# Start-up scale factors: row sums moved to the Scalar engine, and cross-partition maxima moved from GPSIMD all-reduces to TensorE transposes

A Trainium2 kernel in raw Bass, reviewed for correctness before it was run.

## The reference

~~~python
import numpy as np
import jax
import jax.numpy as jnp
def _softmax(x, axis=-1):
    return jax.nn.softmax(x, axis=axis)
def _gelu(x):
    return jax.nn.gelu(x, approximate=True)
def _silu(x):
    return jax.nn.silu(x)
def _sigmoid(x):
    return jax.nn.sigmoid(x)
def _layernorm(x, axis=-1, eps=1e-05):
    m = jnp.mean(x, axis=axis, keepdims=True)
    v = jnp.var(x, axis=axis, keepdims=True)
    return (x - m) / jnp.sqrt(v + eps)
def _scatter_add(tgt, idx, src, axis=0):
    return tgt.at[idx].add(src)
def _segment_sum(src, seg, n):
    return jax.ops.segment_sum(src, seg, n)
kernel_name = 'mk_seq_postln_d1_jaxref_r4_864b27'
def setup_inputs(seed: int=0):
    np.random.seed(seed)
    _w = jnp.asarray
    def _L0_attn_setup():
        import jax, jax.numpy as jnp
        import numpy as np
        B, L, DM = (4, 512, 256)
        key = jax.random.key(seed)
        ks = jax.random.split(key, 13)
        n = lambda k, shape, s=1.0: jax.random.normal(k, shape, dtype=jnp.float32) * s
        W_SCALE = 0.02
        K_SCALE = 0.02
        return {'u': n(ks[0], (B, L, DM)), 'Wq': n(ks[1], (DM, DM), W_SCALE), 'bq': n(ks[2], (DM,), W_SCALE), 'Wk': n(ks[3], (DM, DM), W_SCALE), 'bk': n(ks[4], (DM,), W_SCALE), 'Wv': n(ks[5], (DM, DM), W_SCALE), 'bv': n(ks[6], (DM,), W_SCALE), 'k_kernel': n(ks[7], (DM, L), K_SCALE), 'k_D': n(ks[8], (DM,)), 'ssm_kernel': n(ks[9], (DM, L), K_SCALE), 'D': n(ks[10], (DM,)), 'Wo': n(ks[11], (DM, DM), W_SCALE), 'bo': n(ks[12], (DM,), W_SCALE)}
    _L0_attn_in = _L0_attn_setup()
    def _L0_ffn_setup():
        import jax, jax.numpy as jnp
        import numpy as np
        import math
        BETA = 0.9
        THRESHOLD = 1.0
        NUM_STEPS = 5
        ALPHA = 2.0
        @jax.custom_vjp
        def spike_fn(u):
            return (u > 0).astype(u.dtype)
        def _spike_fwd(u):
            return (spike_fn(u), u)
        def _spike_bwd(u, g):
            s = jnp.pi / 2.0 * ALPHA * u
            return (g * (ALPHA / 2.0) / (1.0 + s * s),)
        spike_fn.defvjp(_spike_fwd, _spike_bwd)
        key = jax.random.key(seed)
        k1, k2, k3 = jax.random.split(key, 3)
        n_embd = 256
        x = jax.random.normal(k1, (4, 512, n_embd), dtype=jnp.float32)
        W_fc = jax.random.normal(k2, (4 * n_embd, n_embd), dtype=jnp.float32) / math.sqrt(n_embd)
        W_proj = jax.random.normal(k3, (n_embd, 4 * n_embd), dtype=jnp.float32) / math.sqrt(4 * n_embd)
        return {'x': x, 'W_fc': W_fc, 'W_proj': W_proj}
    _L0_ffn_in = _L0_ffn_setup()
    _d = {'L0_attn_u': _L0_attn_in['u'], 'L0_attn_Wq': _L0_attn_in['Wq'], 'L0_attn_bq': _L0_attn_in['bq'], 'L0_attn_Wk': _L0_attn_in['Wk'], 'L0_attn_bk': _L0_attn_in['bk'], 'L0_attn_Wv': _L0_attn_in['Wv'], 'L0_attn_bv': _L0_attn_in['bv'], 'L0_attn_k_kernel': _L0_attn_in['k_kernel'], 'L0_attn_k_D': _L0_attn_in['k_D'], 'L0_attn_ssm_kernel': _L0_attn_in['ssm_kernel'], 'L0_attn_D': _L0_attn_in['D'], 'L0_attn_Wo': _L0_attn_in['Wo'], 'L0_attn_bo': _L0_attn_in['bo'], 'L0_ffn_W_fc': _L0_ffn_in['W_fc'], 'L0_ffn_W_proj': _L0_ffn_in['W_proj']}
    _x0 = _d['L0_attn_u']
    _d['L0_attn_u'] = jax.random.normal(jax.random.fold_in(jax.random.key(seed), 1), (16, 512, 256), dtype=_x0.dtype)
    del _x0
    return _d
def reference(L0_attn_u, L0_attn_Wq, L0_attn_bq, L0_attn_Wk, L0_attn_bk, L0_attn_Wv, L0_attn_bv, L0_attn_k_kernel, L0_attn_k_D, L0_attn_ssm_kernel, L0_attn_D, L0_attn_Wo, L0_attn_bo, L0_ffn_W_fc, L0_ffn_W_proj):
    def _L0_attn_ref(u, Wq, bq, Wk, bk, Wv, bv, k_kernel, k_D, ssm_kernel, D, Wo, bo):
        import jax, jax.numpy as jnp
        import numpy as np
        B, L, DM = (4, 512, 256)
        Lseq = u.shape[1]
        fft_size = 2 * Lseq
        q = jnp.einsum('blh,dh->bdl', u, Wq) + bq[None, :, None]
        k = jnp.einsum('blh,dh->bdl', u, Wk) + bk[None, :, None]
        v = jnp.einsum('blh,dh->bdl', u, Wv) + bv[None, :, None]
        k_kernel_f = jnp.fft.rfft(k_kernel, n=fft_size)
        k_f = jnp.fft.rfft(k, n=fft_size)
        shift_k = jnp.fft.irfft(k_kernel_f[None] * k_f, n=fft_size)[..., :Lseq]
        k = shift_k + k_D[None, :, None] * k
        kv = k * v
        kv_f = jnp.fft.rfft(kv, n=fft_size)
        ssm_kernel_f = jnp.fft.rfft(ssm_kernel, n=fft_size)
        y = jnp.fft.irfft(kv_f * ssm_kernel_f[None], n=fft_size)[..., :Lseq]
        y = y + kv * D[None, :, None]
        y = y * q
        y = jnp.swapaxes(y, 1, 2)
        return jnp.einsum('blh,oh->blo', y, Wo) + bo
    def _L0_ffn_ref(x, W_fc, W_proj):
        import jax, jax.numpy as jnp
        import numpy as np
        import math
        BETA = 0.9
        THRESHOLD = 1.0
        NUM_STEPS = 5
        ALPHA = 2.0
        @jax.custom_vjp
        def spike_fn(u):
            return (u > 0).astype(u.dtype)
        def _spike_fwd(u):
            return (spike_fn(u), u)
        def _spike_bwd(u, g):
            s = jnp.pi / 2.0 * ALPHA * u
            return (g * (ALPHA / 2.0) / (1.0 + s * s),)
        spike_fn.defvjp(_spike_fwd, _spike_bwd)
        h = jnp.square(jax.nn.relu(jnp.einsum('bsd,fd->bsf', x, W_fc)))
        y = jnp.einsum('bsf,df->bsd', h, W_proj)
        def step(mem, _):
            reset = jax.lax.stop_gradient(spike_fn(mem - THRESHOLD))
            mem_new = BETA * mem + y - reset * THRESHOLD
            spk = spike_fn(mem_new - THRESHOLD)
            return (mem_new, spk)
        mem0 = jnp.zeros_like(y)
        _, spks = jax.lax.scan(step, mem0, None, length=NUM_STEPS)
        return jnp.sum(spks, axis=0) / NUM_STEPS
    x = L0_attn_u
    x = _layernorm(x + _L0_attn_ref(x, L0_attn_Wq, L0_attn_bq, L0_attn_Wk, L0_attn_bk, L0_attn_Wv, L0_attn_bv, L0_attn_k_kernel, L0_attn_k_D, L0_attn_ssm_kernel, L0_attn_D, L0_attn_Wo, L0_attn_bo), axis=-1)
    x = _layernorm(x + _L0_ffn_ref(x, L0_ffn_W_fc, L0_ffn_W_proj), axis=-1)
    return x
_drawn_inputs = setup_inputs
def setup_inputs(seed=0):
    import zlib
    import numpy as np
    out = dict(_drawn_inputs(seed))
    spreads = {}
    factors = {'L0_attn_bq': 8.0,
     'L0_attn_bk': 8.0,
     'L0_attn_bv': 8.0,
     'L0_attn_k_kernel': 5.25,
     'L0_attn_k_D': 2.704,
     'L0_attn_ssm_kernel': 5.227}
    for name, (base, spread) in spreads.items():
        noise = np.random.default_rng([zlib.crc32(name.encode()), seed]).standard_normal(out[name].shape)
        drawn = base * np.exp(spread * noise) if base else spread * noise
        out[name] = jnp.asarray(drawn.astype(out[name].dtype))
    for name, factor in factors.items():
        out[name] = (out[name] * factor).astype(out[name].dtype)
    return out
~~~

## The kernel before

This version passed the check below.

Parts that the change does not touch are left out, as marked.

~~~python
from contextlib import ExitStack
import concourse.bass as bass
from concourse import mybir
ALU = mybir.AluOpType
ACT = mybir.ActivationFunctionType
F32 = mybir.dt.float32
F16 = mybir.dt.float16
BF16 = mybir.dt.bfloat16
I32 = mybir.dt.int32
AX = mybir.AxisListType
P = 128
B, L, D, F = 16, 512, 256, 1024
NI = L // P
DT = D // P
FT = F // P
TOK = B * L
COL = NI * B
CH = 32
NC = D // CH
G = 8
GPC = CH // G
NG = D // G
HG = G // 2
HP = P // 2
QP = P // 4
ROWS = P + D * 2 * L
NCOPY = 16
SLICE = G * 2 * L
AHEAD = 8
NKP = 2 * AHEAD
NU = 8
UP = TOK // NU
BOTH = 4
PIECES = 2
EPS = 1e-5
X1S = 2.0 ** 10
cW, cK1, cK2, cF, cP, cH, cLK, cLV, cBK, cBV, cL1 = range(11)
NST = 11
def spike_thresholds():
# ... lines 40 to 60 left out
def build(nc, uT, u, wcat, wk_n, wv_n, bias, bo, k1, k2, kd1, kd2, woT, wfT, wpT, out):
    theta = spike_thresholds()
    STAIRS = 2 * len(theta)
    w16_dram = nc.dram_tensor("w16_dram", [P, NC, 2, DT * 3 * CH], F16, kind="Internal").ap()
    ksplit_dram = nc.dram_tensor("ksplit_dram", [2, D * 2 * L], F16, kind="Internal").ap()
    kpad_dram = nc.dram_tensor("kpad_dram", [2, NCOPY, ROWS], F16, kind="Internal").ap()
    with ExitStack() as ctx:
        def sb(name, shape, dt):
            return ctx.enter_context(nc.sbuf_tensor(name, shape, dt))
        def sem(name):
            return ctx.enter_context(nc.semaphore(name))
        qy = sb("qy", [P, D * COL], F32)
        ident = sb("ident", [P, P], F32)
        ident16 = sb("ident16", [P, P], BF16)
        part_max = sb("part_max", [P, 16], F32)
        all_max = sb("all_max", [P, 16], F32)
        u_maxima = sb("u_maxima", [P, NU + 2], F32)
        u_max = sb("u_max", [P, 1], F32)
        data_max = sb("data_max", [P, 4], F32)
        w_scale = sb("w_scale", [P, 6], F32)
        w_unscale = sb("w_unscale", [P, 6], F32)
        d_scale = sb("d_scale", [P, 3], F32)
        d_unscale = sb("d_unscale", [P, 3], F32)
        relu_scale = sb("relu_scale", [P, 1], F32)
        scratch = sb("scratch", [P, 16], F32)
        read_factor = sb("read_factor", [P, 8], F32)
        stair_at = sb("stair_at", [P, 8], F32)
        cell = sb("cell", [P, 2], F32)
        eps = sb("eps", [P, NI], F32)
        half_neg = sb("half_neg", [P, NI], F32)
        KB = 256
        arena = sb("arena", [P, 628 * KB // 4], F32)
        at = [0]
        def part(kb, dt, pattern=None, **dims):
            a = arena[:, int(at[0]):int(at[0] + kb * KB)]
            at[0] += kb * KB
            if dt != F32:
                a = a.bitcast(dt)
            return a.rearrange(pattern, **dims) if pattern else a
        u16 = part(64, F16, "p (a t n) -> p a t n", a=2, t=DT)
        kbuf = part(8, F32, "p (a b n) -> p a b n", a=GPC, b=GPC)
        vbuf = part(8, F32, "p (a b n) -> p a b n", a=GPC, b=GPC)
        kv = part(2, F32)
        wcur = part(0.75, F16, "p (a t n) -> p a t n", a=2, t=DT)
        wnext = part(0.75, F16, "p (a t n) -> p a t n", a=2, t=DT)
        kv16 = part(4, F16, "p (r a n) -> p r a n", r=2, a=2)
        k16 = part(2, F16, "p (a n) -> p a n", a=2)
        causal = part(0.25, F16)
        zeros = part(0.25, F16)
        bias_b = part(3, F32, "p (c s d) -> p c s d", c=NC, s=3)
        t_at = at[0]
        T = part(8 * 8, F16, "p (k c a n) -> p k c a n", k=8, c=HG, a=2)
        step_st = k16[:, 0, 0:P]
        at[0] = 0
        w16 = part(6, F16, "p (c a x) -> p c a x", c=NC, a=2)
        at[0] = t_at + 4 * 8 * KB
        k_st = part(8, F32, "p (c t n) -> p c t n", c=2, t=DT)
        ksplit = part(8, F16, "p (c t a n) -> p c t a n", c=2, t=DT, a=2)
        w_st = part(6, F32, "p (c x) -> p c x", c=NC)
        wn_st = part(4, F32, "p (c t n) -> p c t n", c=2, t=DT)
        kd_st = part(0.25, F32)[:, 0:2 * DT].rearrange("p (c t) -> p c t", c=2)
        at[0] = 0
        wf16 = part(8, F16, "p (a t n) -> p a t n", a=2, t=DT)
        wp16 = part(8, F16, "p (a t n) -> p a t n", a=2, t=FT)
        spread_max = part(0.5, F32)
        at[0] = 20 * KB
        stage_at = at[0]
        wf_st = part(8, F32, "p (t n) -> p t n", t=DT)
        wp_st = part(8, F32, "p (t n) -> p t n", t=FT)
        at[0] = stage_at
        h_square = part(8, F32, "p (r n) -> p r n", r=4)
        h16 = part(16, F16, "p (a f n) -> p a f n", a=2, f=FT)
        yT = part(4, F32, "p (t n) -> p t n", t=DT)
        wo = part(2, F32, "p (t n) -> p t n", t=DT)
        bo_b = part(1, F32)
        sum1 = part(4, F32, "p (i n) -> p i n", i=NI)
        u_bo = part(8, F32, "p (r i n) -> p r i n", r=2, i=NI)
        y_seq = part(8, F32, "p (r i n) -> p r i n", r=2, i=NI)
        x1 = part(8, F32, "p (r i n) -> p r i n", r=2, i=NI)
        x16 = part(8, F16, "p (r a t n) -> p r a t n", r=2, a=2, t=DT)
        relu_h = part(16, F32, "p (r n) -> p r n", r=FT)
        spike_count = part(2, BF16)
        x2 = part(4, F32, "p (i n) -> p i n", i=NI)
# ... lines 144 to 149 left out
        ps = ctx.enter_context(nc.psum_tensor("ps", [P, 8, 512], F32))
        PA = ps[:, 0:4, :]
        PAS = (PA, ps[:, 4:8, :])
        PC1 = ps[:, 4:6, :]
        PC2 = ps[:, 6:8, :]
        PT = ps[:, 0:2, :]
        PW = ps[:, 2:4, :]
        PN = PW.rearrange("p a (i n) -> p (a i) n", n=D)
        PH = ps[:, 4:6, :]
        PD = ps[:, 6:8, :]
        ld_k, ld_w, ld_b, ld_wf, ld_wp, ld_wo = (sem(n) for n in ("ld_k", "ld_w", "ld_b", "ld_wf", "ld_wp", "ld_wo"))
        ld_u = [sem(f"ld_u{n}") for n in range(NU)]
        id_zero, id_done, part_max_done, all_max_done = (
            sem(n) for n in ("id_zero", "id_done", "part_max_done", "all_max_done"))
        u_maxima_done, u_max_done, scales1, scale_u, scales2 = (
            sem(n) for n in ("u_maxima_done", "u_max_done", "scales1", "scale_u", "scales2"))
        part_max2_done, turned2, spread2, all_max2_done, scales3 = (
            sem(n) for n in ("part_max2_done", "turned2", "spread2", "all_max2_done", "scales3"))
        all_max2_read = sem("all_max2_read")
        vlink = sem("vlink")
        w_scaled, w_hi, w_lo, f_hi, f_lo = (sem(n) for n in ("w_scaled", "w_hi", "w_lo", "f_hi", "f_lo"))
        u_hi, u_lo, u_scaled, u_lo_pool = (sem(n) for n in ("u_hi", "u_lo", "u_scaled", "u_lo_pool"))
        kpad_zero, kpad_hi, kpad_lo, kpad_head, ksplit_out, w16_out = (
            sem(n) for n in ("kpad_zero", "kpad_hi", "kpad_lo", "kpad_head", "ksplit_out", "w16_out"))
        kpad_out = [sem(f"kpad_out{n}") for n in range(NKP)]
        t_in = [sem(f"t_in{n}") for n in range(4)]
        t2_in = [sem(f"t2_in{n}") for n in range(4)]
        t2_zero = sem("t2_zero")
        t_zero, c1_masked, c2_masked, c2_copied = (
            sem(n) for n in ("t_zero", "c1_masked", "c2_masked", "c2_copied"))
        c1_copied = [sem(f"c1_copied{n}") for n in range(2)]
        c1_half, c2_half, c2_widened, causal_done = (
            sem(n) for n in ("c1_half", "c2_half", "c2_widened", "causal_done"))
        ld_wcur, ld_wnext, wcur_ready = (sem(n) for n in ("ld_wcur", "ld_wnext", "wcur_ready"))
        proj, proj_read, keys_read, k_hi, k_lo = (sem(n) for n in ("proj", "proj_read", "keys_read", "k_hi", "k_lo"))
        kv_ready, kv_hi, kv_lo, y_ready = (sem(n) for n in ("kv_ready", "kv_hi", "kv_lo", "y_ready"))
# ... lines 186 to 201 left out
        GC = G * COL
        u_st = qy[:, :].rearrange("p (t n) -> p t n", t=DT)
        y_by_token = qy[:, :].rearrange("p (d i b) -> p i d b", d=D, i=NI)
        POOL_PIECES = (5, 7)
# ... lines 206 to 209 left out
        def group_in(buf, s):
            nth = s % GPC
            return buf[:, :, nth] if s % PAIR < GPC else buf[:, nth]
        def keys_of(s):
            return group_in(kbuf, s).rearrange("p q (m b) -> p q m b", b=4)
# ... lines 215 to 225 left out
        PAIR = 2 * GPC
# ... lines 227 to 234 left out
        def _(sp):
            for c, k in enumerate((k1, k2)):
                sp.dma_start(k_st[:, c], k.rearrange("(t p) n -> p t n", p=P)).then_inc(ld_k, 16)
            sp.dma_start(w_st, wcat).then_inc(ld_w, 16)
            for c, w in enumerate((wk_n, wv_n)):
                sp.dma_start(wn_st[:, c], w.rearrange("(t p) n -> p t n", p=P)).then_inc(ld_w, 16)
            for n in range(NU):
                sp.dma_start(u_st[:, :, n * UP:(n + 1) * UP],
                             uT.rearrange("(t p) n -> p t n", p=P)[:, :, n * UP:(n + 1) * UP]).then_inc(ld_u[n], 16)
            def spread(g):
                at, n = g * SLICE, SLICE // 16
                for conv in range(2):
                    src = ksplit_dram[conv, at:at + SLICE].rearrange("(r n) -> r n", n=n)
                    dst = kpad_dram[conv, :, P + at:P + at + SLICE].rearrange("k (r n) -> r k n", n=n)
                    sp.dma_start(dst, src.unsqueeze(1).to_broadcast([16, NCOPY, n])).then_inc(kpad_out[g % NKP], 16)
            def load_windows(conv, half, g):
                row = HG * 2 * L
# ... lines 252 to 260 left out
                else:
                    for n in range(PIECES):
                        sp.dma_start(windows1_of(g, half)[0:HP, n * c:(n + 1) * c].rearrange("p c a n -> p (c a n)"),
                                     bass.AP(first.tensor, first.offset + n * run,
                                             [[ROWS - HP // NCOPY, NCOPY], [-1, HP // NCOPY], [1, run]])
                                     ).then_inc(t_in[g % 2 * 2 + half], 16)
            def load_w(chunk, dst, done):
                sp.dma_start(dst.rearrange("p a t x -> p (a t x)"),
                             w16_dram[:, chunk:chunk + 1].rearrange("p c a x -> p (c a x)")).then_inc(done, 16)
            sp.wait_ge(w16_out, 16)
            load_w(0, wcur, ld_wcur)
# ... lines 272 to 289 left out
            def load_u(b, r):
                sp.dma_start(u_bo[:, r], u[bass.ds(b * NI, NI)].rearrange("i p n -> p i n")).then_inc(ld_u_seq[r], 16)
            for s in range(NG):
                chunk = s // GPC + 2
# ... lines 294 to 314 left out
            def store(b, r):
                sp.wait_ge(out_ready, b + 1)
                sp.dma_start(out[bass.ds(b * NI, NI)].rearrange("i p n -> p i n"), out_buf[:, r]).then_inc(stored[r], 16)
            def next_u(b, r):
                sp.wait_ge(sum1_ready, b - 1)
# ... lines 320 to 328 left out
            store(B - 3, 1)
            store(B - 2, 0)
            store(B - 1, 1)
            for r in range(2):
                sp.wait_ge(stored[r], 16 * (B // 2))
        @block.scalar
        def _(act):
            for c, d in enumerate((kd1, kd2)):
                act.dma_start(kd_st[:, c], d.rearrange("(t p) -> p t", p=P),
                              allow_slow_non_contiguous=True).then_inc(ld_k, 16)
            act.dma_start(bias_b.rearrange("p c s d -> p (c s d)"), bias.partition_broadcast(P)).then_inc(ld_b, 16)
            def as_pairs(dst, src):
                return dst.bitcast(F32), src.bitcast(F32)
            act.wait_ge(id_done, 2)
            nc.scalar.activation(*as_pairs(causal, step_st), ACT.Copy).then_inc(causal_done, 1)
            act.wait_ge(scales1, 1)
            nc.scalar.activation(w_st, w_st, ACT.Copy, scale=w_scale[:, cW:cW + 1]).then_inc(w_scaled, 1)
            act.wait_ge(w_scaled, 1)
            nc.scalar.activation(w16[:, :, 0], w_st, ACT.Copy).then_inc(w_hi, 1)
            for c in range(2):
                nc.scalar.activation(k_st[:, c], k_st[:, c], ACT.Copy,
                                     scale=w_scale[:, cK1 + c:cK1 + c + 1]).then_inc(w_scaled, 1)
            for c in range(2):
                act.wait_ge(w_scaled, c + 2)
                nc.scalar.activation(ksplit[:, c, :, 0], k_st[:, c], ACT.Copy).then_inc(kpad_hi, 1)
            act.wait_ge(w_lo, 1)
            act.wait_ge(w_hi, 1)
            act.dma_start(w16_dram, w16).then_inc(w16_out, 16)
            act.wait_ge(kpad_lo, 2)
            act.wait_ge(kpad_hi, 2)
            for c in range(2):
                act.dma_start(ksplit_dram[c].rearrange("(t p n) -> p t n", p=P, t=DT),
                              ksplit[:, c].rearrange("p t a n -> p t (a n)")).then_inc(ksplit_out, 16)
            act.wait_ge(scale_u, 1)
            act.wait_ge(w16_out, 16)
            for n in range(NU):
                piece, hi = u_st[:, :, n * UP:(n + 1) * UP], u16[:, 0, :, n * UP:(n + 1) * UP]
                if n in POOL_PIECES:
# ... lines 367 to 403 left out
            def norm(half, i, r):
                src, dst = (sum1, x1[:, r]) if half == 0 else (x2, out_buf[:, r])
                act.wait_ge((shift1_ready, shift2_ready)[half], i + 1)
                for j in range(NI):
                    last = nc.scalar.activation(dst[:, j], src[:, j], ACT.Identity, bias=neg_mean[:, half, j:j + 1],
                                                scale=inv_root[:, half, j:j + 1])
                last.then_inc((x1_ready, out_ready)[half], 1)
# ... lines 411 to 421 left out
            HI_LAG = 3
# ... lines 423 to 461 left out
            norm(1, B - 1, 1)
        @block.gpsimd
        def _(pool):
            nc.gpsimd.memset(ident[:, :], 0.0).then_inc(id_zero, 1)
            nc.gpsimd.memset(zeros, 0.0).then_inc(kpad_zero, 1)
            nc.gpsimd.memset(step_st, 1.0).then_inc(id_zero, 1)
            nc.gpsimd.memset(half_neg[:, :], -0.5).then_inc(id_zero, 1)
            nc.gpsimd.memset(eps[:, :], EPS).then_inc(id_zero, 1)
            pool.wait_ge(id_zero, 4)
            nc.gpsimd.affine_select(out=ident[:, :], in_=ident[:, :], compare_op=ALU.not_equal, fill=1.0,
                                    base=0, pattern=[[-1, P]], channel_multiplier=1).then_inc(id_done, 1)
            nc.gpsimd.affine_select(out=step_st, in_=step_st, compare_op=ALU.is_ge, fill=0.0,
                                    base=0, pattern=[[1, P]], channel_multiplier=-1).then_inc(id_done, 1)
            pool.wait_ge(id_done, 1)
            nc.gpsimd.tensor_copy(ident16[:, :], ident[:, :]).then_inc(id_done, 1)
            pool.wait_ge(part_max_done, 1)
            nc.gpsimd.partition_all_reduce(all_max[:, 0:NST], part_max[:, 0:NST], P, bass.bass_isa.ReduceOp.max
                                           ).then_inc(all_max_done, 1)
            pool.wait_ge(w_hi, 1)
            nc.gpsimd.tensor_tensor(w16[:, :, 1], w_st, w16[:, :, 0], ALU.subtract).then_inc(w_lo, 1)
            for c in range(2):
                pool.wait_ge(kpad_hi, c + 1)
                nc.gpsimd.tensor_tensor(ksplit[:, c, :, 1], k_st[:, c], ksplit[:, c, :, 0], ALU.subtract
                                        ).then_inc(kpad_lo, 1)
            pool.wait_ge(u_maxima_done, 1)
            nc.gpsimd.partition_all_reduce(u_max[:, :], u_maxima[:, NU:NU + 1], P, bass.bass_isa.ReduceOp.max
                                           ).then_inc(u_max_done, 1)
            def k_part(s, g):
                pool.wait_ge(k_hi, g + 1)
                nc.gpsimd.tensor_tensor(by_quarter(k16[:, 1]), keys_of(s), by_quarter(k16[:, 0]),
                                        ALU.subtract).then_inc(k_lo, 1)
            def step(s, base, more):
                if not (isinstance(base, int) and base + s == NG - 1):
                    k_part(s + 1, base + s + 1)
                pool.wait_ge(kv_hi, base + s + 1)
                nc.gpsimd.tensor_tensor(kv16[:, s % 2, 1], kv, kv16[:, s % 2, 0], ALU.subtract).then_inc(kv_lo, 1)
            def split_u(n):
                pool.wait_ge(u_hi, n + 1)
                cols = slice(n * UP, (n + 1) * UP)
                nc.gpsimd.tensor_tensor(u16[:, 1, :, cols], u_st[:, :, cols], u16[:, 0, :, cols], ALU.subtract
                                        ).then_inc(u_lo_pool, 1)
            for n in POOL_PIECES:
                split_u(n)
            k_part(0, 0)
            phase1(pool, step)
            def gather(i, r):
                if not isinstance(i, int) or i >= 2:
                    pool.wait_ge(y_turned, i - 1)
                nc.gpsimd.tensor_copy(y_seq[:, r], y_by_token[:, :, :, bass.ds(i, 1)].rearrange("p i d b -> p i (d b)")
                                      ).then_inc(y_seq_ready, 1)
            def add_bo(i, r, nth):
                pool.wait_ge(ld_u_seq[r], 16 * nth)
                nc.gpsimd.tensor_tensor(u_bo[:, r], u_bo[:, r],
                                        bo_b[:, 0:D].unsqueeze(1).to_broadcast([P, NI, D]), ALU.add
                                        ).then_inc(u_bo_ready, 1)
            def h_part(i, f):
                pool.wait_ge(h_hi, i * FT + f + 1)
                nc.gpsimd.tensor_tensor(h16[:, 1, f], h_square[:, f % 4], h16[:, 0, f], ALU.subtract).then_inc(h_lo, 1)
            def root(half, i):
                pool.wait_ge((moments1_ready, moments2_ready)[half], i + 1)
                nc.gpsimd.tensor_tensor(var_eps[:, half], mean_var[:, half, :, 1], eps[:, :], ALU.add
                                        ).then_inc(var_eps_ready[half], 1)
                pool.wait_ge(var_eps_ready[half], i + 1)
                nc.gpsimd.tensor_tensor(inv_root[:, half], var_eps[:, half], half_neg[:, :], ALU.pow
                                        ).then_inc((root1_ready, root2_ready)[half], 1)
            pool.wait_ge(ld_wo, 32)
            add_bo(0, 0, 1)
            add_bo(1, 1, 1)
            pool.wait_ge(y_ready, NG)
            gather(1, 1)
            gather(2, 0)
            root(0, 0)
            def body(i, r, nth, left, first=False):
                if left:
                    root(0, i + 1)
# ... lines 537 to 540 left out
                if left > 1:
                    add_bo(i + 2, r, nth)
                if left > 2:
                    gather(i + 3, 1 - r)
            body(0, 0, 2, 3, True)
            with pool.Fori(0, B // 2 - 2) as pair:
                body(pair * 2 + 1, 1, pair + 2, 3)
                body(pair * 2 + 2, 0, pair + 3, 3)
# ... lines 549 to 551 left out
            root(1, B - 1)
        @block.tensor
        def _(pe):
            def project(quarter, n, banks=PA, before=0):
                if not isinstance(n, int) or n > before:
                    pe.wait_ge(proj_read, n - before)
                for b in range(4 * quarter, 4 * quarter + 4):
                    for i in range(NI):
                        o = banks[:, i, b % 4 * P:b % 4 * P + 3 * CH]
                        tok = b * L + i * P
                        k = 0
                        for t in range(DT):
                            for x, w in ((0, 0), (0, 1), (1, 0)):
                                last = nc.tensor.matmul(o, u16[:, x, t, tok:tok + P],
                                                        wcur[:, w, t],
                                                        start=(k == 0), stop=(k == 3 * DT - 1))
                                k += 1
                last.then_inc(proj, 1)
            def convolve(half, out, data, taps, done):
                for c in range(HG):
                    ch = half * HG + c
                    k = 0
                    for delta in range(NI):
                        cols = (NI - delta) * B
                        for tp, xp in ((0, 0), (0, 1), (1, 0)):
                            last = nc.tensor.matmul(out[:, ch * COL + delta * B:(ch + 1) * COL],
                                                    taps(c, tp)[:, delta * P:(delta + 1) * P],
                                                    data[:, xp, ch * COL:ch * COL + cols],
                                                    start=(k == 0), stop=(k == 3 * NI - 1))
                            k += 1
                last.then_inc(done, 1)
            pe.wait_ge(ld_wcur, 16)
            for quarter in range(GPC):
                pieces = (quarter + 1) * NU // GPC
                by_pool = sum(n < pieces for n in POOL_PIECES)
                pe.wait_ge(u_lo, pieces - by_pool)
                if by_pool:
                    pe.wait_ge(u_lo_pool, by_pool)
                project(quarter, quarter, PAS[quarter % 2], 1)
            def conv1(s, g):
                pe.wait_ge(k_lo, g + 1)
                if not isinstance(g, int) or g >= 2:
                    pe.wait_ge(kv_ready, g - 1)
                for half in range(2):
                    pe.wait_ge(c1_copied[half], g + 1)
                    convolve(half, PC1[:, s % 2], k16, lambda c, a: windows1_of(s, half)[:, c, a], c1_half)
            def conv2(s, g):
# ... lines 599 to 605 left out
            def step(g):
# ... lines 607 to 613 left out
                if g:
                    conv2(g - 1, g - 1)
            def pair_of_steps(nth):
                g = FIRST + 2 * nth
                with pe.If(nth < (NG - GPC - FIRST) // 2):
                    with pe.If(nth % 2 == 0):
                        pe.wait_ge(wcur_ready, nth + FIRST // 2 + 2)
                        project(0, g + GPC)
                    with pe.Else():
                        project(2, g + GPC)
                conv1(0, g)
                conv2(1, g - 1)
                with pe.If(nth < (NG - GPC - FIRST) // 2):
                    with pe.If(nth % 2 == 0):
                        project(1, g + 1 + GPC)
                    with pe.Else():
# ... lines 630 to 632 left out
            FIRST = GPC
            for g in range(FIRST):
                step(g)
            with pe.Fori(0, (NG - FIRST) // 2) as nth:
                pair_of_steps(nth)
            conv2(NG - 1, NG - 1)
            pe.wait_ge(id_done, 3)
            pe.wait_ge(part_max2_done, 1)
            nc.tensor.transpose(ps[0:3, 0, 0:P], part_max[:, cF:cF + 3], ident[:, :]).then_inc(turned2, 1)
            pe.wait_ge(spread2, 1)
            nc.tensor.transpose(ps[:, 1, 0:3], spread_max[0:3, :], ident[0:3, 0:3]).then_inc(all_max2_done, 1)
            def turn(src, done):
                for i in range(NI):
                    for t in range(DT):
                        last = nc.tensor.transpose(PT[:, t, i * P:(i + 1) * P], src[:, i, t * P:(t + 1) * P],
                                                   ident[:, :])
                last.then_inc(done, 1)
            def turn_y(i, r):
                if isinstance(i, int) and i == 0:
# ... lines 652 to 713 left out
            def turn_counts(i, left):
# ... lines 715 to 717 left out
                for j in range(NI):
                    for t in range(DT):
                        last = nc.tensor.matmul(PN[:, j, t * P:(t + 1) * P], spike_count[:, t * L + j * P:t * L + (j + 1) * P],
                                                ident16[:, :], start=True, stop=True)
                last.then_inc(counts_turned, 1)
# ... lines 723 to 756 left out
        def _(dve):
            links = [0]
            def link(ins):
                links[0] += 1
                ins.then_inc(vlink, 1)
                dve.wait_ge(vlink, links[0])
            def pow2(dst, inv, src, tmp):
                link(nc.vector.tensor_scalar(tmp, src, 1e-12, None, ALU.max))
                link(nc.vector.tensor_scalar(tmp.bitcast(I32), tmp.bitcast(I32), 0x7F800000, None, ALU.bitwise_and))
                link(nc.vector.tensor_scalar(dst.bitcast(I32), tmp.bitcast(I32), -1.0, float(268 << 23),
                                             ALU.mult, ALU.add))
                link(nc.vector.tensor_scalar(inv.bitcast(I32), dst.bitcast(I32), -1.0, float(254 << 23),
                                             ALU.mult, ALU.add))
            nc.vector.memset(T[HP:P, 0:4].rearrange("p k c a n -> p (k c a) n")[:, :, 0:HP], 0.0).then_inc(t_zero, 1)
            link(nc.vector.memset(part_max[:, :], 0.0))
            dve.wait_ge(ld_k, 64)
            for c in range(2):
                tap0 = k_st[:, c, :, 0:1].rearrange("p t o -> p (t o)")
                link(nc.vector.tensor_tensor(tap0, tap0, kd_st[:, c], ALU.add))
            def max_abs(dst, src, axis=AX.XY):
                link(nc.vector.tensor_reduce(dst, src, axis, ALU.max, apply_absolute_value=True))
            def max_of_row_sums(col, src, n):
                link(nc.vector.tensor_reduce(scratch[:, 0:n], src, AX.X, ALU.add, apply_absolute_value=True))
                max_abs(part_max[:, col:col + 1], scratch[:, 0:n], AX.X)
            for c in range(2):
                max_abs(part_max[:, cK1 + c:cK1 + c + 1], k_st[:, c])
            max_of_row_sums(cL1, k_st[:, 0], DT)
            dve.wait_ge(ld_w, 48)
            max_abs(part_max[:, cW:cW + 1], w_st)
            max_of_row_sums(cLK, wn_st[:, 0], DT)
            max_of_row_sums(cLV, wn_st[:, 1], DT)
            dve.wait_ge(ld_b, 16)
            for col, s in ((cBK, 0), (cBV, 1)):
                max_abs(part_max[:, col:col + 1], bias_b[:, :, s])
            dve.wait_ge(vlink, links[0])
            nc.vector.tensor_copy(part_max[:, NST:NST + 1], part_max[:, 0:1]).then_inc(part_max_done, 1)
            dve.wait_ge(all_max_done, 1)
            pow2(w_scale[:, 0:3], w_unscale[:, 0:3], all_max[:, 0:3], scratch[:, 0:3])
            nc.vector.memset(part_max[:, cF:cF + 3], 0.0).then_inc(scales1, 1)
            for n in range(NU):
                dve.wait_ge(ld_u[n], 16)
                max_abs(u_maxima[:, n:n + 1], u_st[:, :, n * UP:(n + 1) * UP])
            nc.vector.tensor_reduce(u_maxima[:, NU:NU + 1], u_maxima[:, 0:NU], AX.X, ALU.max).then_inc(u_maxima_done, 1)
            dve.wait_ge(u_max_done, 1)
            pow2(d_scale[:, 0:1], d_unscale[:, 0:1], u_max[:, :], scratch[:, 0:1])
            nc.vector.memset(cell[:, 0:1], 0.0).then_inc(scale_u, 1)
            link(nc.vector.tensor_scalar(scratch[:, 0:1], u_max[:, :], all_max[:, cLV:cLV + 1], all_max[:, cBV:cBV + 1],
                                         ALU.mult, ALU.add))
            link(nc.vector.tensor_scalar(data_max[:, 1:2], u_max[:, :], all_max[:, cLK:cLK + 1], all_max[:, cBK:cBK + 1],
                                         ALU.mult, ALU.add))
            link(nc.vector.tensor_scalar(data_max[:, 2:3], data_max[:, 1:2], all_max[:, cL1:cL1 + 1], scratch[:, 0:1],
                                         ALU.mult, ALU.mult))
            pow2(d_scale[:, 1:3], d_unscale[:, 1:3], data_max[:, 1:3], scratch[:, 1:3])
            uw = read_factor[:, 1:2]
            link(nc.vector.tensor_tensor(uw, d_unscale[:, 0:1], w_unscale[:, cW:cW + 1], ALU.mult))
            nc.vector.tensor_tensor(read_factor[:, 0:1], uw, d_scale[:, 1:2], ALU.mult)
            link(nc.vector.tensor_scalar(scratch[:, 0:1], d_scale[:, 2:3], d_unscale[:, 1:2], w_unscale[:, cK1:cK1 + 1], ALU.mult, ALU.mult))
            link(nc.vector.tensor_tensor(read_factor[:, 2:3], scratch[:, 0:1], uw, ALU.mult))
            nc.vector.tensor_scalar(read_factor[:, 3:4], d_unscale[:, 2:3], w_unscale[:, cK2:cK2 + 1], uw, ALU.mult, ALU.mult)
            nc.vector.tensor_scalar(bias_b[:, :, 1], bias_b[:, :, 1], scratch[:, 0:1], None, ALU.mult)
            nc.vector.tensor_scalar(bias_b[:, :, 2], bias_b[:, :, 2], d_scale[:, 0:1], w_scale[:, cW:cW + 1],
                                    ALU.mult, ALU.mult)
# ... lines 819 to 828 left out
            def bias_of(chunk, s):
                b = bias_b[:, bass.ds(chunk, 1), s].rearrange("p c d -> p (c d)")
                return b.to_broadcast([P, CH, NI * 4])
            def read_scaled(s, buf, quarter, r, chunk, banks):
                src, factor, bias_s = tiles_of(banks, s), read_factor[:, 2 * s:2 * s + 1], bias_of(chunk, s)
                if r == 0:
                    return nc.vector.scalar_tensor_tensor(buf[:, quarter].rearrange("p b (d m) -> p (b d) m", d=G),
                                                          src, factor, bias_s, ALU.mult, ALU.add)
                for n in range(GPC):
                    some = slice(n * G, (n + 1) * G)
                    last = nc.vector.scalar_tensor_tensor(buf[:, n, quarter].rearrange("p (d m) -> p d m", d=G),
                                                          src[:, some], factor, bias_s[:, some], ALU.mult, ALU.add)
                return last
            def read_keys_queries(quarter, r, n, chunk, banks=PA):
                dve.wait_ge(proj, n + 1)
                read_scaled(0, kbuf, quarter, r, chunk, banks).then_inc(keys_read, 1)
                dst = quarter_of(qy[:, bass.ds(chunk * CH * COL, CH * COL)], quarter)
                nc.vector.tensor_tensor(dst.rearrange("p (d i) b -> p d i b", i=NI),
                                        tiles_of(banks, 2).rearrange("p d (i b) -> p d i b", b=4),
                                        bias_of(chunk, 2).rearrange("p d (i b) -> p d i b", b=4), ALU.add)
            def read_values(quarter, r, chunk, banks=PA):
                read_scaled(1, vbuf, quarter, r, chunk, banks).then_inc(proj_read, 1)
# ... lines 851 to 856 left out
            def mask(conv, s, g, half):
# ... lines 858 to 861 left out
                if conv:
                    tri, all_taps = windows2_of(g, half)[0:QP, :, :, 0:QP], causal[0:QP, 0:QP]
                    all_taps = all_taps.unsqueeze(1).unsqueeze(1).to_broadcast([QP, 2, HG, QP])
                else:
                    tri = windows1_of(s, half)[0:HP].rearrange("p c a n -> p (c a) n")[:, :, 0:HP]
# ... lines 867 to 899 left out
            windows1(1, 1)
            dve.wait_ge(u_lo, NU - len(POOL_PIECES))
            dve.wait_ge(u_lo_pool, len(POOL_PIECES))
            dve.wait_ge(w16_out, 16)
# ... lines 904 to 952 left out
            link(nc.vector.tensor_reduce(scratch[0:3, 8:9], ps[0:3, 0, 0:P], AX.X, ALU.max))
            nc.vector.tensor_copy(spread_max[0:3, :], scratch[0:3, 8:9].to_broadcast([3, P])).then_inc(spread2, 1)
            dve.wait_ge(all_max2_done, 1)
            nc.vector.tensor_copy(all_max[:, 3:6], ps[:, 1, 0:3]).then_inc(all_max2_read, 1)
            dve.wait_ge(all_max2_read, 1)
            pow2(w_scale[:, 3:6], w_unscale[:, 3:6], all_max[:, 3:6], scratch[:, 0:3])
# ... lines 959 to 968 left out
            nc.vector.scalar_tensor_tensor(wf16[:, 1], wf_st, w_scale[:, cF:cF + 1], wf16[:, 0],
                                           ALU.mult, ALU.subtract).then_inc(f_lo, 1)
            def norm_factors(half, i, src):
                dve.wait_ge((sum1_ready, sum2_ready)[half], i + 1)
                for j in range(NI):
# ... lines 974 to 984 left out
            def first_sum(i, r):
# ... lines 986 to 989 left out
                nc.vector.tensor_tensor(sum1.rearrange("p i n -> p (i n)"), PW.rearrange("p a n -> p (a n)"),
                                        u_bo[:, r].rearrange("p i n -> p (i n)"), ALU.add).then_inc(sum1_ready, 1)
                norm_factors(0, i, sum1)
            def split_x(i, r):
# ... lines 994 to 1001 left out
            def spikes(i, half, edges):
                dve.wait_ge(down_done, i * 2 + half + 1)
                y, c = PD[:, half], spike_count[:, half * 512:(half + 1) * 512]
                for n in edges:
                    if n == 0:
                        ins = nc.vector.tensor_scalar(c, y, stair_at[:, 0:1], None, ALU.is_gt)
                    else:
                        dve.wait_ge(stair, i * STAIRS + half * len(theta) + n)
                        ins = nc.vector.scalar_tensor_tensor(c, y, stair_at[:, n:n + 1], c, ALU.is_gt, ALU.add)
                    ins.then_inc(stair, 1)
            def second_sum(i, r, first):
                dve.wait_ge(counts_turned, i + 1)
# ... lines 1014 to 1029 left out
            last.then_inc(moments1_ready, 1)
            nc.vector.memset(cell[:, 0:1], 0.0).then_inc(sum1_ready, 1)
            norm_shift(0, 0)
            dve.wait_ge(f_hi, 2)
# ... lines 1034 to 1062 left out
def kernel(**inputs):
# ... lines 1064 to 1079 left out
    for name, a in arrays.items():
        ins[f"in_{name}"] = np.ascontiguousarray(a)
        args.append(nc.dram_tensor(f"in_{name}", a.shape, mybir.dt.from_np(a.dtype), kind="ExternalInput").ap())
    args.append(nc.dram_tensor("out", (B * NI, P, D), F32, kind="ExternalOutput").ap())
# ... lines 1084 to 1087 left out
~~~

## The change

The change shortens the serial start of the kernel, where the magnitudes of weights, taps and input are reduced to power-of-two scales. The Scalar engine now takes the absolute row sums of `wn_st` and `k_st[:, 0]` with `ACT.Abs` and `accum_out`, while the Vector engine computes the other maxima. The two `partition_all_reduce` calls on GPSIMD are replaced by `cross_max`. It transposes the per-partition maxima into PSUM, reduces them on the Vector engine, spreads each result along a row, and transposes back so that every partition holds the maximum.

~~~diff
--- before.py
+++ after.py
@@ -75,8 +75,9 @@
         part_max = sb("part_max", [P, 16], F32)
         all_max = sb("all_max", [P, 16], F32)
         u_maxima = sb("u_maxima", [P, NU + 2], F32)
         u_max = sb("u_max", [P, 1], F32)
+        row_sums = sb("row_sums", [P, 6], F32)
         data_max = sb("data_max", [P, 4], F32)
         w_scale = sb("w_scale", [P, 6], F32)
         w_unscale = sb("w_unscale", [P, 6], F32)
         d_scale = sb("d_scale", [P, 3], F32)
@@ -124,8 +125,11 @@
         wp16 = part(8, F16, "p (a t n) -> p a t n", a=2, t=FT)
         spread_max = part(0.5, F32)
         at[0] = 20 * KB
         stage_at = at[0]
+        at[0] = 32 * KB
+        row_junk = part(12, F32, "p (n k) -> p n k", n=6)
+        at[0] = stage_at
         wf_st = part(8, F32, "p (t n) -> p t n", t=DT)
         wp_st = part(8, F32, "p (t n) -> p t n", t=FT)
         at[0] = stage_at
         h_square = part(8, F32, "p (r n) -> p r n", r=4)
@@ -166,8 +170,10 @@
         part_max2_done, turned2, spread2, all_max2_done, scales3 = (
             sem(n) for n in ("part_max2_done", "turned2", "spread2", "all_max2_done", "scales3"))
         all_max2_read = sem("all_max2_read")
         vlink = sem("vlink")
+        taps_ready, row_sums_done = (sem(n) for n in ("taps_ready", "row_sums_done"))
+        turned0, spread0, max_read = (sem(n) for n in ("turned0", "spread0", "max_read"))
         w_scaled, w_hi, w_lo, f_hi, f_lo = (sem(n) for n in ("w_scaled", "w_hi", "w_lo", "f_hi", "f_lo"))
         u_hi, u_lo, u_scaled, u_lo_pool = (sem(n) for n in ("u_hi", "u_lo", "u_scaled", "u_lo_pool"))
         kpad_zero, kpad_hi, kpad_lo, kpad_head, ksplit_out, w16_out = (
             sem(n) for n in ("kpad_zero", "kpad_hi", "kpad_lo", "kpad_head", "ksplit_out", "w16_out"))
@@ -340,8 +346,16 @@
             def as_pairs(dst, src):
                 return dst.bitcast(F32), src.bitcast(F32)
             act.wait_ge(id_done, 2)
             nc.scalar.activation(*as_pairs(causal, step_st), ACT.Copy).then_inc(causal_done, 1)
+            def add_rows(src, size, n):
+                nc.scalar.activation(row_junk[:, n, 0:size], src, ACT.Abs, accum_out=row_sums[:, n:n + 1]).then_inc(row_sums_done, 1)
+            act.wait_ge(ld_w, 48)
+            for n in range(2 * DT):
+                add_rows(wn_st[:, n // DT, n % DT], D, DT + n)
+            act.wait_ge(taps_ready, 1)
+            for n in range(DT):
+                add_rows(k_st[:, 0, n], L, n)
             act.wait_ge(scales1, 1)
             nc.scalar.activation(w_st, w_st, ACT.Copy, scale=w_scale[:, cW:cW + 1]).then_inc(w_scaled, 1)
             act.wait_ge(w_scaled, 1)
             nc.scalar.activation(w16[:, :, 0], w_st, ACT.Copy).then_inc(w_hi, 1)
@@ -473,20 +487,14 @@
             nc.gpsimd.affine_select(out=step_st, in_=step_st, compare_op=ALU.is_ge, fill=0.0,
                                     base=0, pattern=[[1, P]], channel_multiplier=-1).then_inc(id_done, 1)
             pool.wait_ge(id_done, 1)
             nc.gpsimd.tensor_copy(ident16[:, :], ident[:, :]).then_inc(id_done, 1)
-            pool.wait_ge(part_max_done, 1)
-            nc.gpsimd.partition_all_reduce(all_max[:, 0:NST], part_max[:, 0:NST], P, bass.bass_isa.ReduceOp.max
-                                           ).then_inc(all_max_done, 1)
             pool.wait_ge(w_hi, 1)
             nc.gpsimd.tensor_tensor(w16[:, :, 1], w_st, w16[:, :, 0], ALU.subtract).then_inc(w_lo, 1)
             for c in range(2):
                 pool.wait_ge(kpad_hi, c + 1)
                 nc.gpsimd.tensor_tensor(ksplit[:, c, :, 1], k_st[:, c], ksplit[:, c, :, 0], ALU.subtract
                                         ).then_inc(kpad_lo, 1)
-            pool.wait_ge(u_maxima_done, 1)
-            nc.gpsimd.partition_all_reduce(u_max[:, :], u_maxima[:, NU:NU + 1], P, bass.bass_isa.ReduceOp.max
-                                           ).then_inc(u_max_done, 1)
             def k_part(s, g):
                 pool.wait_ge(k_hi, g + 1)
                 nc.gpsimd.tensor_tensor(by_quarter(k16[:, 1]), keys_of(s), by_quarter(k16[:, 0]),
                                         ALU.subtract).then_inc(k_lo, 1)
@@ -579,8 +587,18 @@
                                                     data[:, xp, ch * COL:ch * COL + cols],
                                                     start=(k == 0), stop=(k == 3 * NI - 1))
                             k += 1
                 last.then_inc(done, 1)
+            def cross_max(src, n, nth, ready, done):
+                pe.wait_ge(ready, 1)
+                nc.tensor.transpose(ps[0:n, 6, 0:P], src, ident[:, :]).then_inc(turned0, 1)
+                pe.wait_ge(spread0, nth + 1)
+                nc.tensor.transpose(ps[:, 7, 0:n], spread_max[0:n, :], ident[0:n, 0:n]).then_inc(done, 1)
+            pe.wait_ge(id_done, 3)
+            cross_max(part_max[:, 0:NST], NST, 0, part_max_done, all_max_done)
+            pe.wait_ge(max_read, 1)
+            cross_max(u_maxima[:, NU:NU + 1], 1, 1, u_maxima_done, u_max_done)
+            pe.wait_ge(max_read, 2)
             pe.wait_ge(ld_wcur, 16)
             for quarter in range(GPC):
                 pieces = (quarter + 1) * NU // GPC
                 by_pool = sum(n < pieces for n in POOL_PIECES)
@@ -771,34 +789,43 @@
             link(nc.vector.memset(part_max[:, :], 0.0))
             dve.wait_ge(ld_k, 64)
             for c in range(2):
                 tap0 = k_st[:, c, :, 0:1].rearrange("p t o -> p (t o)")
-                link(nc.vector.tensor_tensor(tap0, tap0, kd_st[:, c], ALU.add))
+                ins = nc.vector.tensor_tensor(tap0, tap0, kd_st[:, c], ALU.add)
+                link(ins)
             def max_abs(dst, src, axis=AX.XY):
                 link(nc.vector.tensor_reduce(dst, src, axis, ALU.max, apply_absolute_value=True))
             def max_of_row_sums(col, src, n):
                 link(nc.vector.tensor_reduce(scratch[:, 0:n], src, AX.X, ALU.add, apply_absolute_value=True))
                 max_abs(part_max[:, col:col + 1], scratch[:, 0:n], AX.X)
+            nc.vector.memset(cell[:, 0:1], 0.0).then_inc(taps_ready, 1)
             for c in range(2):
                 max_abs(part_max[:, cK1 + c:cK1 + c + 1], k_st[:, c])
-            max_of_row_sums(cL1, k_st[:, 0], DT)
             dve.wait_ge(ld_w, 48)
             max_abs(part_max[:, cW:cW + 1], w_st)
-            max_of_row_sums(cLK, wn_st[:, 0], DT)
-            max_of_row_sums(cLV, wn_st[:, 1], DT)
+            dve.wait_ge(row_sums_done, 3 * DT)
+            for n, col in enumerate((cL1, cLK, cLV)):
+                max_abs(part_max[:, col:col + 1], row_sums[:, n * DT:(n + 1) * DT], AX.X)
             dve.wait_ge(ld_b, 16)
             for col, s in ((cBK, 0), (cBV, 1)):
                 max_abs(part_max[:, col:col + 1], bias_b[:, :, s])
             dve.wait_ge(vlink, links[0])
             nc.vector.tensor_copy(part_max[:, NST:NST + 1], part_max[:, 0:1]).then_inc(part_max_done, 1)
-            dve.wait_ge(all_max_done, 1)
+            def cross_max(n, nth, dst, done):
+                dve.wait_ge(turned0, nth + 1)
+                link(nc.vector.tensor_reduce(scratch[0:n, 8:9], ps[0:n, 6, 0:P], AX.X, ALU.max))
+                nc.vector.tensor_copy(spread_max[0:n, :], scratch[0:n, 8:9].to_broadcast([n, P])).then_inc(spread0, 1)
+                dve.wait_ge(done, 1)
+                nc.vector.tensor_copy(dst, ps[:, 7, 0:n]).then_inc(max_read, 1)
+                dve.wait_ge(max_read, nth + 1)
+            cross_max(NST, 0, all_max[:, 0:NST], all_max_done)
             pow2(w_scale[:, 0:3], w_unscale[:, 0:3], all_max[:, 0:3], scratch[:, 0:3])
             nc.vector.memset(part_max[:, cF:cF + 3], 0.0).then_inc(scales1, 1)
             for n in range(NU):
                 dve.wait_ge(ld_u[n], 16)
                 max_abs(u_maxima[:, n:n + 1], u_st[:, :, n * UP:(n + 1) * UP])
             nc.vector.tensor_reduce(u_maxima[:, NU:NU + 1], u_maxima[:, 0:NU], AX.X, ALU.max).then_inc(u_maxima_done, 1)
-            dve.wait_ge(u_max_done, 1)
+            cross_max(1, 1, u_max[:, :], u_max_done)
             pow2(d_scale[:, 0:1], d_unscale[:, 0:1], u_max[:, :], scratch[:, 0:1])
             nc.vector.memset(cell[:, 0:1], 0.0).then_inc(scale_u, 1)
             link(nc.vector.tensor_scalar(scratch[:, 0:1], u_max[:, :], all_max[:, cLV:cLV + 1], all_max[:, cBV:cBV + 1],
                                          ALU.mult, ALU.add))
~~~

## The check

The check is the build for the chip, then a run in the instruction-level simulator with its race detector on. The run must end, and the outputs must be finite and agree with the reference within bounds. The ways it can end:

A. it passes
B. a data race: two accesses to the same memory (SBUF, PSUM or DRAM) that nothing orders, a PSUM bank conflict among them
C. a semaphore race: a wait that different increments can meet, or an increment or clear that is not ordered with a wait and can change what the wait sees
D. deadlock or hang: instructions wait on each other for ever, whether the build finds the cycle, the simulator stops, or the run times out
E. NaN or inf turns up in an output or on the way
F. wrong values: finite, but they differ from the reference by more than the check allows
G. a read of memory that was never written or still holds another tile's data, or an access out of bounds
H. the build refuses the kernel: no space, an operand or instruction that the hardware rules do not allow, or a check of the builder such as low-precision accumulation
I. the chip stops the program with an error

## The review, before the run

**Arena overlap.** `row_junk` starts at 32 KB and spans 6 × 512 × 4 B = 12 KB, so it covers 32–44 KB. That lies in `u16[:, 1]` (32–64 KB).
- `w16` (0–6 KB) and `spread_max` (16–16.5 KB) do not touch it, and `at[0] = stage_at` restores the cursor.
- Nothing reads `row_junk`. The low halves of `u16` are written later by DVE, which has passed `dve.wait_ge(row_sums_done, 3 * DT)`, or by Pool after `u_hi`. ACT raises `u_hi` only after `scale_u`. This is ordered.

`spread_max` overlays `u16[:, 0, 1, 0:256]`. ACT writes that after `scale_u`. DVE raises `scale_u` only after waiting on `u_max_done`, which PE's last early read of `spread_max` increments. This is ordered.

**Row sums.** ACT reads `wn_st` after `ld_w` reaches 48, which is all three DMAs. It reads `k_st[:, 0]` after `taps_ready`. The memset raising `taps_ready` follows both linked tap additions, and those follow `ld_k` at 64.
- There are 4 + 2 = 6 increments against a wait of 6.
- Columns 2–3 hold wk, 4–5 hold wv and 0–1 hold the taps. This matches `enumerate((cL1, cLK, cLV))`.
- The later in-place scaling of `k_st` and `w_st` waits on `scales1`, after all these reads.
- `wn_st` lies inside `T`. The DVE wait for 6 and then `scales1` put its reads ahead of the `w16_out` and `ksplit_out` chains that feed the window loads.
- The repeated memset of `cell` is ordered through `taps_ready`, ACT, `row_sums_done`, DVE.

**cross_max handshake.**
- Round 0: `part_max_done` → `turned0`=1 → `spread0`=1 → `all_max_done` → `max_read`=1.
- Round 1: `u_maxima_done` → `turned0`=2 → `spread0`=2 → `u_max_done` → `max_read`=2.
- Each semaphore has one incrementing engine, and no second increment can happen before the first has been consumed.
- `part_max[:, cF:cF + 3]` is cleared only after DVE has seen `turned0`, so PE's read is done.
- Rewriting `spread_max` and `scratch[:, 8:9]` in round 1 follows `all_max_done`.

**PSUM.** Only banks 6 and 7 are used. PE waits for `max_read` 1 before reusing bank 6. It waits for 2 before any projection, so quarter 1 on `PAS[1]` (banks 4–7) cannot meet a pending DVE read.

**Deadlock.** PE's early waits need `id_done` 3 (Pool, from local memsets), DVE maxima and `ld_u`. ACT issues the `kd_st` and bias DMAs before its new waits. DVE needs only DMAs, six ACT sums and PE. None of these needs `ld_wcur` or a projection, so no cycle exists. Pool lost two waits, but its later work still waits on `w_hi`, `kpad_hi` and `u_hi`, which follow the scales.

**Shapes and initialisation.** [128,11] → [11,128] → [128,11], and the same with 1 in place of 11, match the identity slices. The later code already does this with 3, an odd count. The transposes are fp32, so the odd-count rule for narrow transposes does not apply. Every PSUM and `spread_max` element read has been written. Columns cF, cP and cH are zeroed by the first memset.

**Numerics.** The reductions are the same up to summation order, and they only feed power-of-two scales. The Trainium skill's "ScalarE: Activation LUTs" page lists abs among the cheap functions carried by every table set, and an accumulator output is a normal form of the instruction.

**Capacity.** `qy` (64 KB) and the arena (157 KB) leave about 3 KB of 224 KB. The identities take 768 B and the small tensors a few hundred bytes. `row_sums` adds 24 B. Five semaphores are added, and the visible count stays under the 256 on the core, of which some are reserved.

**Least trusted place:** `add_rows`, for how `ACT.Abs` with `accum_out` and a default bias is accepted and whether the sum overwrites `row_sums`. The one-row transposes and the tight SBUF come next.

Chances: A 86%, B 4%, C 1%, D 2%, E 1%, F 1%, G 1%, H 4%, I 0%.

Forecast: A

## The result

The version passed the check. It also gave the right result on a Trainium2 chip.

## An earlier try

An earlier version of this change failed with a data race:

~~~text
RaceCondition: Single-core race (core 0)
WRITE(arena) without proper synchronization with prior op WRITE(arena) which is Activation instruction #5, but this WRITE is only synchronized with Activation instructions through #0.
Prior Instruction I-569 : ACT Activation wait:S[ld_w]>=48 out=[dt.float32@arena_set+8192:[[40192, 128], [1, 256]], dt.float32@row_sums_set+2:[[6, 128], [1, 1]]] in=[dt.float32@arena_set+37632:[[40192, 128], [1, 256]], 0, 1, 0] func=ActivationFunctionType.Abs  update:S[row_sums_done]++1
Current Instruction I-570 : ACT Activation out=[dt.float32@arena_set+8192:[[40192, 128], [1, 256]], dt.float32@row_sums_set+3:[[6, 128], [1, 1]]] in=[dt.float32@arena_set+37888:[[40192, 128], [1, 256]], 0, 1, 0] func=ActivationFunctionType.Abs  update:S[row_sums_done]++1
Prior Instruction Traceback:
  File 
~~~

From that version to this one:

~~~diff
--- before.py
+++ after.py
@@ -121,19 +121,19 @@
         wn_st = part(4, F32, "p (c t n) -> p c t n", c=2, t=DT)
         kd_st = part(0.25, F32)[:, 0:2 * DT].rearrange("p (c t) -> p c t", c=2)
         at[0] = 0
         wf16 = part(8, F16, "p (a t n) -> p a t n", a=2, t=DT)
         wp16 = part(8, F16, "p (a t n) -> p a t n", a=2, t=FT)
         spread_max = part(0.5, F32)
         at[0] = 20 * KB
         stage_at = at[0]
         at[0] = 32 * KB
-        row_junk = part(2, F32)
+        row_junk = part(12, F32, "p (n k) -> p n k", n=6)
         at[0] = stage_at
         wf_st = part(8, F32, "p (t n) -> p t n", t=DT)
         wp_st = part(8, F32, "p (t n) -> p t n", t=FT)
         at[0] = stage_at
         h_square = part(8, F32, "p (r n) -> p r n", r=4)
         h16 = part(16, F16, "p (a f n) -> p a f n", a=2, f=FT)
         yT = part(4, F32, "p (t n) -> p t n", t=DT)
         wo = part(2, F32, "p (t n) -> p t n", t=DT)
         bo_b = part(1, F32)
@@ -342,19 +342,19 @@
             for c, d in enumerate((kd1, kd2)):
                 act.dma_start(kd_st[:, c], d.rearrange("(t p) -> p t", p=P),
                               allow_slow_non_contiguous=True).then_inc(ld_k, 16)
             act.dma_start(bias_b.rearrange("p c s d -> p (c s d)"), bias.partition_broadcast(P)).then_inc(ld_b, 16)
             def as_pairs(dst, src):
                 return dst.bitcast(F32), src.bitcast(F32)
             act.wait_ge(id_done, 2)
             nc.scalar.activation(*as_pairs(causal, step_st), ACT.Copy).then_inc(causal_done, 1)
             def add_rows(src, size, n):
-                nc.scalar.activation(row_junk[:, 0:size], src, ACT.Abs, accum_out=row_sums[:, n:n + 1]).then_inc(row_sums_done, 1)
+                nc.scalar.activation(row_junk[:, n, 0:size], src, ACT.Abs, accum_out=row_sums[:, n:n + 1]).then_inc(row_sums_done, 1)
             act.wait_ge(ld_w, 48)
             for n in range(2 * DT):
                 add_rows(wn_st[:, n // DT, n % DT], D, DT + n)
             act.wait_ge(taps_ready, 1)
             for n in range(DT):
                 add_rows(k_st[:, 0, n], L, n)
             act.wait_ge(scales1, 1)
             nc.scalar.activation(w_st, w_st, ACT.Copy, scale=w_scale[:, cW:cW + 1]).then_inc(w_scaled, 1)
             act.wait_ge(w_scaled, 1)
~~~

## Which parts matter

Each of these was run through the same check:

- the change without its part at lines 344 to 479 (from `act.wait_ge(scales1, 1)`) of the kernel before: deadlocked ("DeadlockException: Deadlock detected! / simulate(): machine quiescent with 27 timeline(s) still parked — deadlock: /   core 0 I-1558: parked on SemWait { wait: SyncWait { sync_type: semaphore, id: 116, ant_name: Some("part_max_done"), wait_mode: sem_ge_imm, wait_value: Some(1), wait_reg: None }, receive_overhead_ns: 35 }")
- the change without its part at lines 486 to 583 (from `pool.wait_ge(u_maxima_done, 1)`) of the kernel before: deadlocked ("DeadlockException: Deadlock detected! / simulate(): machine quiescent with 31 timeline(s) still parked — deadlock: /   core 0 I-1566: parked on SemWait { wait: SyncWait { sync_type: semaphore, id: 136, ant_name: Some("w_hi"), wait_mode: sem_ge_imm, wait_value: Some(1), wait_reg: None }, receive_overhead_ns: 35 }")
- the change without its part at lines 793 to 800 (from `dve.wait_ge(all_max_done, 1)`) of the kernel before: deadlocked ("DeadlockException: Deadlock detected! / simulate(): machine quiescent with 25 timeline(s) still parked — deadlock: /   core 0 I-1566: parked on SemWait { wait: SyncWait { sync_type: semaphore, id: 136, ant_name: Some("w_hi"), wait_mode: sem_ge_imm, wait_value: Some(1), wait_reg: None }, receive_overhead_ns: 35 }")

## Why

**The junk output of the six row sums.** This place failed in the earlier try. There `row_junk` was `part(2, F32)`, and every call wrote `row_junk[:, 0:size]`. The tool names two ACT writes to `arena_set+8192` with nothing ordering them.

Their sums go to `row_sums_set+2` and `+3`. With `DT + n` and DT = 2, these are trips n = 0 and n = 1 of the `wn_st` loop. Offset 8192 is 32 × 256 floats, the start of `row_junk`. The second activation starts with no wait, so program order on ACT did not satisfy the detector.

The version that passes gives each call its own slice, `row_junk[:, n, 0:size]`, with `part(12, F32, "p (n k) -> p n k", n=6)`. Six slices of 512 floats fill 8192 to 11264. Indices 2 to 5 serve `wn_st` and 0 to 1 serve `k_st`, so no slice is written twice. The shown difference changes only this, and the race is gone. Five of the six slices would have left two calls in one slice (not run).

**The later owner of those bytes.** The range lies in `u16[:, 1, 0]`. Pool's piece n = 5 covers arena floats 10752 to 11264 within that plane, exactly the sixth slice. Pool waits on `u_hi`. ACT comes to `act.wait_ge(scale_u, 1)` before the split of `u`, and DVE raises `scale_u` only after `dve.wait_ge(row_sums_done, 3 * DT)`. The six increments meet the wait of 6.

**The cross-engine handshake.** PE transposes into bank 6 and raises `turned0`. DVE reduces, writes `spread_max` and raises `spread0`. PE transposes into bank 7 and raises `done`, then DVE copies out and raises `max_read`. Across the two rounds, every reuse of `spread_max`, `scratch[0:n, 8:9]` and banks 6 and 7 follows a completed read. Three runs show that no side may be missing:

- The part at lines 344 to 479 holds ACT's sums and, by its line range, the removal of Pool's first all-reduce. Without it, DVE stops at `row_sums_done`, which precedes its increment of `part_max_done` in code. The tool shows a waiter on `part_max_done`.
- The part at lines 486 to 583 holds the removal of Pool's second all-reduce and PE's `cross_max`. Without it, DVE stops at `turned0`, before it can raise `scales1`. ACT waits for `scales1` before it can raise `w_hi`, and Pool waits at `w_hi`, where the tool finds a parked instruction.
- Without DVE's `cross_max`, PE stops at `spread0`, before it can raise `all_max_done`. DVE waits there, before `scales1`, and Pool is again at `w_hi`.

**The read of the result.** `pow2` reads `all_max` and `u_max` just after the copy from PSUM. `dve.wait_ge(max_read, nth + 1)` orders this read on the same engine. The Trainium skill's page "VectorE: DVE Perf Modes" reports stale reads on trn2 between consecutive Vector instructions with no semaphore. Dropping this wait was not run.

**What is not settled.** PE's two waits on `max_read` look redundant: `u_maxima_done` already follows DVE's first wait, and `u_lo` appears to follow `scale_u`. Removing them was not run. In the printed lines the row sums feed only power-of-two scales, so the pass does not show that each sum is exact. The runs with a part left out show that each part is needed for the run to end, but say nothing about how much each ordering edge matters.

## On a chip

The simulator pass leaves open whether `ACT.Abs` with `accum_out` and the one-row transposes act on silicon as modelled; here the chip run gave the right result. Whether the earlier try, with its shared junk slice, would have gone wrong on a chip is not run. By the code nothing reads `row_junk`, so the order of those writes alone would not change a value.

## The review in hindsight

The forecast was right, and the handshake walk supports it: both rounds were counted, each semaphore was tied to one incrementing engine, and the bank and `spread_max` reuse was closed by named waits. The deadlock runs fit the dependencies it listed.

One real flaw is that the arena paragraph says "Nothing reads `row_junk`" and then looks only at later writers from other engines. It never compares the six ACT writes with each other, which is the pair the earlier try raced on. The index `n` in `row_junk[:, n, 0:size]` closes the matter, and the review does not cite it for that. It did name `add_rows` as least trusted, but for operand acceptance and overwriting of `row_sums`, not for overlapping writes.

## What to carry to other kernels

A throwaway output is still a write: when one engine issues several instructions into the same junk buffer with no semaphore between them, the race detector can report a write-after-write even if nobody reads it. Give each its own slice, or wait between them, then check the larger buffer against earlier and later owners of those bytes. When a reduction moves from one engine to a handshake of several, list each increment beside its wait, because here each run with a part left out ended in deadlock.
